# Shorter tails in the two-layer attention and conv kernel: the last attention unit's quotient, projection and residual, the first conv unit's matmul order, and the last conv unit's result buffer and residual add

A Trainium2 kernel in raw Bass, reviewed for correctness before it was run.

## The reference

~~~python
import numpy as np
import jax
import jax.numpy as jnp
def _softmax(x, axis=-1):
    return jax.nn.softmax(x, axis=axis)
def _gelu(x):
    return jax.nn.gelu(x, approximate=True)
def _silu(x):
    return jax.nn.silu(x)
def _sigmoid(x):
    return jax.nn.sigmoid(x)
def _layernorm(x, axis=-1, eps=1e-05):
    m = jnp.mean(x, axis=axis, keepdims=True)
    v = jnp.var(x, axis=axis, keepdims=True)
    return (x - m) / jnp.sqrt(v + eps)
def _scatter_add(tgt, idx, src, axis=0):
    return tgt.at[idx].add(src)
def _segment_sum(src, seg, n):
    return jax.ops.segment_sum(src, seg, n)
kernel_name = 'mk_conv_preact_d2_conv_nchw256_r2_909901'
def setup_inputs(seed: int=0):
    np.random.seed(seed)
    _w = jnp.asarray
    def _rec_inputs():
        import jax
        import jax.numpy as jnp
        _gk = jax.random.key(seed)
        x = -0.000125 + 0.9999 * jax.random.normal(jax.random.fold_in(_gk, 1), (2, 128, 128, 128), jnp.float32)
        return x
    x = _rec_inputs()
    def _L0_conv_setup():
        import jax, jax.numpy as jnp
        import numpy as np
        DIM = 128
        NUM_HEADS = 16
        WS = 8
        key = jax.random.key(seed)
        ks = jax.random.split(key, 6)
        B, C, H, W = (2, DIM, 128, 128)
        std = 1.0 / np.sqrt(C)
        x = jax.random.normal(ks[0], (B, C, H, W), dtype=jnp.float32)
        ac_w = jax.random.normal(ks[1], (C,), dtype=jnp.float32) * std
        ac_b = jax.random.normal(ks[2], (C,), dtype=jnp.float32) * 0.01
        qkv_w = jax.random.normal(ks[3], (3 * C, C), dtype=jnp.float32) * std
        proj_w = jax.random.normal(ks[4], (C, C), dtype=jnp.float32) * std
        proj_b = jax.random.normal(ks[5], (C,), dtype=jnp.float32) * 0.01
        return {'x': x, 'ac_w': ac_w, 'ac_b': ac_b, 'qkv_w': qkv_w, 'proj_w': proj_w, 'proj_b': proj_b}
    _L0_conv_all = _L0_conv_setup()
    _L0_conv_in = {k: v for k, v in _L0_conv_all.items() if k in ('ac_w', 'ac_b', 'qkv_w', 'proj_w', 'proj_b')}
    del _L0_conv_all
    def _L1_conv_setup():
        import jax, jax.numpy as jnp
        import numpy as np
        key = jax.random.key(seed)
        k1, k2, k3 = jax.random.split(key, 3)
        B, C, H, Wd = (16, 128, 56, 56)
        inp = jax.random.normal(k1, (B, C, H, Wd), dtype=jnp.float32)
        W = jax.random.normal(k2, (C, C, 3, 3), dtype=jnp.float32) / np.sqrt(C * 9)
        bias = jax.random.uniform(k3, (C, 1, 1), dtype=jnp.float32)
        return {'inp': inp, 'W': W, 'bias': bias}
    _L1_conv_all = _L1_conv_setup()
    _L1_conv_in = {k: v for k, v in _L1_conv_all.items() if k in ('W', 'bias')}
    del _L1_conv_all
    return {'x': x, 'L0_conv_ac_w': _L0_conv_in['ac_w'], 'L0_conv_ac_b': _L0_conv_in['ac_b'], 'L0_conv_qkv_w': _L0_conv_in['qkv_w'], 'L0_conv_proj_w': _L0_conv_in['proj_w'], 'L0_conv_proj_b': _L0_conv_in['proj_b'], 'L1_conv_W': _L1_conv_in['W'], 'L1_conv_bias': _L1_conv_in['bias']}
def reference(x, L0_conv_ac_w, L0_conv_ac_b, L0_conv_qkv_w, L0_conv_proj_w, L0_conv_proj_b, L1_conv_W, L1_conv_bias):
    import jax
    import jax.numpy as jnp
    def _L0_conv_ref(x, ac_w, ac_b, qkv_w, proj_w, proj_b):
        import jax, jax.numpy as jnp
        import numpy as np
        DIM = 128
        NUM_HEADS = 16
        WS = 8
        B, C, H, W = x.shape
        N = NUM_HEADS
        hd = C // N
        ws = WS
        scale = hd ** (-0.5)
        nh, nw = (H // ws, W // ws)
        g = (x * ac_w[None, :, None, None] + ac_b[None, :, None, None]) * x
        g = jnp.clip(g, 0.0, 6.0)
        qkv = jnp.einsum('bchw,dc->bdhw', g, qkv_w)
        qkv = qkv.reshape(B, 3, N, hd, nh, ws, nw, ws)
        qkv = qkv.transpose(1, 0, 4, 6, 2, 5, 7, 3).reshape(3, B * nh * nw, N, ws * ws, hd)
        q, k, v = (qkv[0], qkv[1], qkv[2])
        attn = jnp.einsum('wnqd,wnkd->wnqk', q, k) * scale
        attn = jax.nn.softmax(attn, axis=-1)
        o = jnp.einsum('wnqk,wnkd->wnqd', attn, v)
        o = o.reshape(B, nh, nw, N, ws, ws, hd)
        o = o.transpose(0, 3, 6, 1, 4, 2, 5).reshape(B, C, H, W)
        out = jnp.einsum('bchw,dc->bdhw', o, proj_w) + proj_b[None, :, None, None]
        return out
    def _L1_conv_ref(inp, W, bias):
        import jax, jax.numpy as jnp
        import numpy as np
        out = jax.lax.conv_general_dilated(inp, W, window_strides=(1, 1), padding=((1, 1), (1, 1)), dimension_numbers=('NCHW', 'OIHW', 'NCHW'))
        return out + bias[None]
    def _gn(v, G=32, eps=1e-05):
        B_, C_, H_, W_ = v.shape
        g = v.reshape(B_, G, C_ // G, H_, W_)
        m = jnp.mean(g, axis=(2, 3, 4), keepdims=True)
        s = jnp.var(g, axis=(2, 3, 4), keepdims=True)
        return ((g - m) / jnp.sqrt(s + eps)).reshape(v.shape)
    def _ln_c(v, eps=1e-06):
        m = jnp.mean(v, axis=1, keepdims=True)
        s = jnp.var(v, axis=1, keepdims=True)
        return (v - m) / jnp.sqrt(s + eps)
    def _ln_t(v, eps=1e-05):
        m = jnp.mean(v, axis=-1, keepdims=True)
        s = jnp.var(v, axis=-1, keepdims=True)
        return (v - m) / jnp.sqrt(s + eps)
    def _to_tokens(v):
        B_, C_, H_, W_ = v.shape
        return v.reshape(B_, C_, H_ * W_).transpose(0, 2, 1)
    def _from_tokens(t, like):
        B_, C_, H_, W_ = like.shape
        return t.transpose(0, 2, 1).reshape(B_, C_, H_, W_)
    x = x + _L0_conv_ref(_gn(x), L0_conv_ac_w, L0_conv_ac_b, L0_conv_qkv_w, L0_conv_proj_w, L0_conv_proj_b)
    x = x + _L1_conv_ref(_gn(x), L1_conv_W, L1_conv_bias)
    return x
_drawn_inputs = setup_inputs
def setup_inputs(seed=0):
    import zlib
    import numpy as np
    out = dict(_drawn_inputs(seed))
    spreads = {}
    factors = {'L0_conv_ac_b': 40.345, 'L0_conv_proj_b': 5.661}
    for name, (base, spread) in spreads.items():
        noise = np.random.default_rng([zlib.crc32(name.encode()), seed]).standard_normal(out[name].shape)
        drawn = base * np.exp(spread * noise) if base else spread * noise
        out[name] = jnp.asarray(drawn.astype(out[name].dtype))
    for name, factor in factors.items():
        out[name] = (out[name] * factor).astype(out[name].dtype)
    return out
~~~

## The kernel before

This version passed the check below.

Parts that the change does not touch are left out, as marked.

~~~python
from contextlib import ExitStack
import concourse.bass as bass
from concourse import mybir
F32 = mybir.dt.float32
F16 = mybir.dt.float16
ALU = mybir.AluOpType
ACT = mybir.ActivationFunctionType
AX = mybir.AxisListType
P = 128
BATCH = 2
C = 128
SIDE = 128
PIX = SIDE * SIDE
HEADS, HD, WS = 16, 8, 8
WIN = WS * WS
GROUPS, GC = 32, 4
EPS = 1e-5
UW = 8
UT = UW * WIN
UCOL = UW * WS
ACROSS = SIDE // UCOL
UNITS = PIX // UT
HR, HG, HJ = 2, 4, 2
PAIRS = UW // 2
EACH = UW // PAIRS
PARTS = 3
ROWS = HJ * HD * PARTS
HROWS = HD * PARTS
HP = HEADS // 2
VC = 4 * HD
HALF = 256
BUFS = 3
FIRST = 5
LAST = 3
G_MAX = 6.0
PAIR_MAX = 4096.0
QKV_SCALE = PAIR_MAX / (G_MAX * C)
CONV_SCALE = 256.0
TINY = 1e-12
CROWS = 8
CUNITS = SIDE // CROWS
XROWS = CROWS + 1
RING = 2 * CROWS + 2
OUTS = 2
WIDE = SIDE + 2
TAPS = 9
PLANES = 4
ROW_TAPS = 3
MATS = PLANES * ROW_TAPS
LOADS = 8
AHEAD = 8
W_AT = -4
SEAM_G = UNITS + 4
SIDE_T = 26
def build(nc, x, ac_w, ac_b, qkv_w, proj_w, proj_b, conv_w, conv_b, out):
    stackd = nc.dram_tensor("stack_scratch", [BUFS, 2, P, PARTS, UT], F16, kind="Internal").ap()
    ctx = ExitStack()
    with ctx:
        def sb(name, shape, dt=F32):
            return ctx.enter_context(nc.sbuf_tensor(name, shape, dt))
# ... lines 61 to 93 left out
        quot = [part(5632 + 2 * HALF * h, 2 * HALF) for h in range(2)]
        scaled = [quot[h][:, 0:HALF] for h in range(2)]
        near = [quot[h][:, HALF:2 * HALF] for h in range(2)]
        ahead = [part(6656 + e * 1024, 1024) for e in range(2)]
        cx = part(8960, XROWS * WIDE).rearrange("p (r c) -> p r c", r=XROWS)
        plane = [part(i * XROWS * (SIDE // 2), XROWS * (SIDE // 2)).rearrange("p (r c) -> p r c", r=XROWS) for i in range(PLANES)]
        x_both = part(2304, PLANES * RING * (SIDE // 2)).bitcast(F16).rearrange("p (k i r c) -> p k i r c", k=2, i=PLANES, r=RING)
        x_hi, x_lo = x_both[:, 0, :, :, :], x_both[:, 1, :, :, :]
        c_out = [part(6912 + i * 1024, 1024).rearrange("p (r c) -> p r c", r=CROWS) for i in range(OUTS)]
        raw_qkv = part(0, 384).rearrange("p (t c) -> p t c", t=3)
        raw_proj = part(384, 128)
        raw_conv = part(2048, C * TAPS).rearrange("p (i k) -> p i k", k=TAPS)
        mixed = part(3200, 2 * ROW_TAPS * C).rearrange("p (m k i) -> p m k i", m=2, k=ROW_TAPS)
        outer = part(5632, ROW_TAPS * C).rearrange("p (k i) -> p k i", k=ROW_TAPS)
        middle = part(6016, ROW_TAPS * C).rearrange("p (k i) -> p k i", k=ROW_TAPS)
        ones = work[0:2, 512:512 + P]
        ps = ctx.enter_context(nc.psum_tensor("ps", [P, 8, 512], F32))
        S_B, ST_B, PV_B, GA, GB = 0, 2, 4, 6, 7
        M_B = PV_B + 1
        NORM, SIDE_NORM, SIDE_SC = 0, ST_B, 12
        names = {}
        def sem(name, per=1):
            s = ctx.enter_context(nc.semaphore(name))
# ... lines 117 to 122 left out
        k_hi_done = sem("k_hi_done"); k_lo_done = sem("k_lo_done")
        v_out = sem("v_out", 4)
        q_sent = sem("q_sent", 32); k_sent = sem("k_sent", 32)
        q_in = sem("q_in", 64); k_in = sem("k_in", 32)
        s_done = sem("s_done", 4); max_done = sem("max_done", 4)
        mt_done = sem("mt_done"); m_hi_done = sem("m_hi_done"); m_lo_done = sem("m_lo_done")
        m_in = sem("m_in", 64)
        st_done = sem("st_done", 4); exp_done = sem("exp_done", 4); pv_done = sem("pv_done", 4)
        ln_done = sem("ln_done", 2); guess_done = sem("guess_done", 2)
        quot_out = sem("quot_out", 2); less_done = sem("less_done", 2); o_done = sem("o_done", 2)
        proj_done = sem("proj_done"); res_done = sem("res_done"); x1_done = sem("x1_done")
        bn_done = sem("bn_done")
        cx_done = sem("cx_done"); planes_done = sem("planes_done", PLANES)
        x_hi_done = sem("x_hi_done", PLANES); x_lo_done = sem("x_lo_done", PLANES); carried = sem("carried")
        conv_done = sem("conv_done", PLANES); base_out = sem("base_out", 2); ends_out = sem("ends_out"); sums_out = sem("sums_out")
        cadd_done = sem("cadd_done", 2)
        out_done = [sem(f"out_done{e}", 16) for e in range(2)]; next_in = sem("next_in", 16); side_in = [sem(f"side_in{e}", 16) for e in range(2)]; side_done = sem("side_done", 2)
        w_in = sem("w_in"); x_in = [sem(f"x_in{i}") for i in range(LOADS)]
        pool_set = sem("pool_set"); pe_step = sem("pe_step"); act_step = sem("act_step")
# ... lines 142 to 145 left out
        COUNTED = [n for n in names if n not in (
            "w_in pool_set pe_step act_step dve_step coef_ready pads_zero "
            "amax_done diag_done scaled_done aggr_done gmean_done dev_done gvar_done log_done root_done side_read weights_done mixed_done".split()) and not n.startswith("x_in")]
        def after(eng, s, unit, k=None):
            name = next(n for n, (h, _) in names.items() if h is s)
            per = names[name][1]
            eng.wait_ge(s, unit * per + (AHEAD * per + (per if k is None else k)))
        def pixels(u):
            return (u // ACROSS) * WS, (u % ACROSS) * UCOL
        def slot(d):
# ... lines 156 to 164 left out
        block = ctx.enter_context(nc.Block())
        def iterations(b, one, late=None, at=0):
            for i in range(0 if b else -FIRST, UNITS + LAST):
                if i == at and late:
# ... lines 169 to 183 left out
        def column(t, s):
            return cx[:, new_rows(t), s:s + SIDE - 1:2]
        def outputs(buf, s):
            return buf.rearrange("p r (c e) -> p (r c) e", e=2)[:, :, s]
        def halves(buf):
            return buf.rearrange("p r (c e) -> p e (r c)", e=2)
        def v_heads(c, e):
# ... lines 191 to 193 left out
        A_SLOPE, A_OFF, A_MEAN, C_SLOPE, C_OFF, C_MINUS = 0, 1, 2, 3, 4, 5
        S_QKV, S_CONV, R_QKV, R_CONV, R_EXP, R_RES, R_MINUS, R_EPS = 0, 1, 2, 3, 4, 5, 6, 8
        @block.sync
        def _(sp):
# ... lines 198 to 209 left out
            for b in range(BATCH):
# ... lines 211 to 257 left out
                def side_load(k):
                    after(sp, side_done, k - 2)
                    row = side_strip(k) * CROWS
                    sp.dma_start(ahead[k % 2].rearrange("p (r c) -> p r c", r=CROWS),
                                 x[1, :, row:row + CROWS, :]).then_inc(side_in[k % 2], 16)
                def refill(t):
                    after(sp, out_done[t % 2], t // 2)
                    after(sp, next_in, t - 1)
                    sp.dma_start(img[:, t * CROWS:t * CROWS + CROWS, :],
                                 x[1, :, t * CROWS:t * CROWS + CROWS, :]).then_inc(next_in, 16)
                if b == 0:
                    side_load(0)
# ... lines 270 to 272 left out
                iterations(b, one, late=(lambda: refill(CUNITS - 1)) if b else None, at=2)
                def conv_one(t, top, bottom):
                    n = t + b * CUNITS
                    more = b + 1 < BATCH
                    after(sp, cadd_done, n)
                    after(sp, out_done[n % 2], n // 2 - 1)
                    sp.dma_start(out[b, :, t * CROWS:t * CROWS + CROWS, :], img[:, t * CROWS:t * CROWS + CROWS, :]).then_inc(out_done[n % 2], 16)
                    if more and t:
                        refill(t - 1)
# ... lines 282 to 285 left out
        def _(pool):
            g = nc.gpsimd
            g.memset(ident[:, :], 0.0).then_inc(pool_set, 1)
            pool.wait_ge(pool_set, 1)
            g.memset(share[:, :], 1.0 / GC).then_inc(pool_set, 1)
            pool.wait_ge(pool_set, 2)
            g.memset(ones[:, :], 1.0).then_inc(pool_set, 1)
            pool.wait_ge(pool_set, 3)
            g.memset(m_all[:, 1, :, :], 0.0).then_inc(pool_set, 1)
            pool.wait_ge(pool_set, 4)
            g.affine_select(out=ident[:, :], in_=ident[:, :], compare_op=ALU.not_equal, fill=1.0,
                            base=0, pattern=[[-1, P]], channel_multiplier=1).then_inc(pool_set, 1)
            pool.wait_ge(pool_set, 5)
            sv = share[:, :].rearrange("p (a c) -> p a c", c=GC)
            g.affine_select(out=sv, in_=sv, compare_op=ALU.is_ge, fill=0.0,
                            base=0, pattern=[[-GC, GROUPS], [0, GC]], channel_multiplier=1).then_inc(pool_set, 1)
            pool.wait_ge(pool_set, 6)
            g.affine_select(out=sv, in_=sv, compare_op=ALU.is_ge, fill=0.0,
                            base=GC - 1, pattern=[[GC, GROUPS], [0, GC]], channel_multiplier=-1).then_inc(pool_set, 1)
            pool.wait_ge(pool_set, 7)
            pool.wait_ge(scaled_done, 1)
            g.memset(q_bd[:, :, :, :, :, :].bitcast(F32), 0.0).then_inc(pool_set, 1)
            pool.wait_ge(pool_set, 8)
            g.memset(k_pl[:, :, :, :], -PAIR_MAX).then_inc(pool_set, 1)
            pool.wait_ge(pool_set, 9)
            g.memset(v_ext[:, :, :, :, :, :], 0.0).then_inc(pool_set, 1)
            pool.wait_ge(pool_set, 10)
            g.memset(adds[:, :, :], 0.0).then_inc(pool_set, 1)
            pool.wait_ge(pool_set, 11)
            for j in range(HJ):
                for c in range(2):
                    at = 2 * HD * j + HD * c
                    g.memset(adds[64 * c:64 * c + 64, j, at:at + HD], 1.0).then_inc(pool_set, 1)
                    pool.wait_ge(pool_set, 12 + 2 * j + c)
            for b in range(BATCH):
                def quotient(d, h):
                    after(pool, quot_out, d, h + 1)
                    after(pool, proj_done, d - 1)
                    g.tensor_scalar(near[h], near[h], -2.0, None, ALU.add).then_inc(less_done, 1)
                    after(pool, less_done, d, h + 1)
                    g.tensor_tensor(o_n[:, HALF * h:HALF * h + HALF], near[h], scaled[h], ALU.mult).then_inc(o_done, 1)
                def weak_part(d):
                    after(pool, g_hi_done, d)
                    g.tensor_tensor(g_lo[:, slot(d), :], gated[:, 1, :], g_hi[:, slot(d), :], ALU.subtract).then_inc(g_lo_done, 1)
                def one(i, m, live):
                    n = i + b * UNITS
                    if live(-2):
                        quotient(n - 2, 1)
                    if live(3) and n + 3 != SEAM_G - 1:
                        weak_part(n + 3)
                    if live(-3):
                        row, col = pixels(i - 3)
                        here = img[:, bass.ds(row, WS), bass.ds(col, UCOL)]
                        after(pool, res_done, n - 3)
                        g.tensor_tensor(here, here, res.rearrange("p (r c) -> p r c", r=WS), ALU.add).then_inc(x1_done, 1)
                    if live(-1):
                        quotient(n - 1, 0)
                iterations(b, one)
                def residual(t, n):
                    c = c_out[n % OUTS].rearrange("p r (c e) -> p (r c) e", e=2)
                    x1 = img[:, t * CROWS:t * CROWS + CROWS, :].rearrange("p r (c e) -> p (r c) e", e=2)
                    after(pool, sums_out, n)
                    if t + 3 < CUNITS:
                        after(pool, planes_done, n + 3, 2)
                    g.tensor_tensor(x1[:, :, 0], c[:, :, 0], x1[:, :, 0], ALU.add).then_inc(cadd_done, 1)
                    if t + 3 < CUNITS:
                        after(pool, planes_done, n + 3, 4)
                    g.tensor_tensor(x1[:, :, 1], x1[:, :, 1], c[:, :, 1], ALU.subtract).then_inc(cadd_done, 1)
                def conv_one(t, top, bottom):
                    if top and b + 1 < BATCH:
                        weak_part(SEAM_G - 1)
                    residual(t, t + b * CUNITS)
                conv_units(conv_one)
        @block.scalar
        def _(act):
            a = nc.scalar
            for n in COUNTED:
                s, per = names[n]
                act.sem_inc(s, AHEAD * per)
            act.preload_act_table_set("natural_log_exp_and_others")
            def root(k, column, bank):
                act.wait_ge(gvar_done, k + 1)
                a.activation(sc[:, column + 5:column + 6], ps[:, bank + 1, 0:1], ACT.Ln, bias=ws[:, R_EPS:R_EPS + 1]).then_inc(log_done, 1)
                act.wait_ge(log_done, k + 1)
                a.activation(sc[:, column + 6:column + 7], sc[:, column + 5:column + 6], ACT.Exp, scale=-0.5).then_inc(root_done, 1)
            act.wait_ge(pe_step, 3)
            a.copy(w_hi[:, :, :], ps[:, 0, 0:3 * P].rearrange("p (t d) -> p t d", t=3)).then_inc(act_step, 1)
            act.wait_ge(pe_step, 4)
            a.copy(pw[:, :], ps[:, 1, 0:P]).then_inc(act_step, 1)
            for b in range(BATCH):
                if b == 0:
                    root(0, 0, NORM)
                def exps(d, p):
# ... lines 379 to 381 left out
                    a.activation(probs[h][:, p % 2, :], ps[:, ST_B:ST_B + 2, :].rearrange("p w t -> p (w t)"), ACT.Exp,
                                 scale=ws[:, R_EXP:R_EXP + 1]).then_inc(exp_done, 1)
                def guesses(d, h):
                    after(act, pv_done, d, 2 * h + 2)
                    after(act, quot_out, d - 1, h + 1)
                    a.activation(guess[h], ps[:, PV_B + h, HALF:2 * HALF], ACT.Ln).then_inc(ln_done, 1)
                    after(act, ln_done, d, h + 1)
                    a.activation(guess[h], guess[h], ACT.Exp, scale=-1.0).then_inc(guess_done, 1)
# ... lines 390 to 393 left out
                def strong_keys(d):
                    after(act, k_done, d)
                    after(act, k_sent, d - 1)
                    a.copy(qk[:, 2, :], ps[:, GB, :]).then_inc(k_hi_done, 1)
                def strong_queries(d):
                    after(act, q_done, d)
# ... lines 400 to 408 left out
                def strong_weights():
                    for j in range(MATS // 4):
                        act.wait_ge(pe_step, 5 + j)
                        a.copy(c_hi[:, 4 * j:4 * j + 4, :], ps[:, 2 + j, :].rearrange("p (t d) -> p t d", d=P)).then_inc(act_step, 1)
                def one(i, m, live):
                    n = i + b * UNITS
                    if live(-1):
                        exps(n - 1, 3)
                    if live(4):
                        strong_part(n + 4)
                    if live(-2):
                        after(act, proj_done, n - 2)
                        after(act, x1_done, n - 3)
                        a.activation(res.rearrange("p (y n x) -> p n y x", y=WS, n=UW),
                                     ps[:, GB, :].rearrange("p (n y x) -> p n y x", y=WS, n=UW), ACT.Identity,
                                     scale=ws[:, R_RES:R_RES + 1], bias=vecs[:, 2:3]).then_inc(res_done, 1)
                    if live(-1):
                        guesses(n - 1, 1)
                    if n == SIDE_T:
                        root(1, SIDE_SC, SIDE_NORM)
# ... lines 429 to 440 left out
                    if live(3):
                        strong_queries(n + 3)
                    if live(0):
                        exps(n, 2)
                        guesses(n, 0)
                iterations(b, one, late=None if b else strong_weights, at=W_AT + 2)
                root(2 + b, 0, NORM)
                def bases(n):
                    after(act, conv_done, n, 2)
                    after(act, cadd_done, n - OUTS)
                    for e, (col, bias) in enumerate(((R_CONV, vecs[:, 3:4]), (R_MINUS, cf[:, C_MINUS:C_MINUS + 1]))):
                        a.activation(outputs(c_out[n % OUTS], e), ps[:, PLANES * (n % 2) + 1, :], ACT.Identity,
                                     scale=ws[:, col:col + 1], bias=bias).then_inc(base_out, 1)
                def conv_one(t, top, bottom):
                    n = t + b * CUNITS
                    def normed(t, n):
                        after(act, planes_done, n - 1)
                        last = XROWS - (1 if t == CUNITS - 1 else 0)
                        r = slice(new_rows(t).start, last)
                        a.activation(cx[:, r, 1:1 + SIDE], img[:, t * CROWS + r.start:t * CROWS + r.stop, :],
                                     ACT.Identity, scale=cf[:, C_SLOPE:C_SLOPE + 1], bias=cf[:, C_OFF:C_OFF + 1]).then_inc(cx_done, 1)
                    def high(i, t, n):
                        after(act, planes_done, n, i + 1)
                        if t % 2 == 0:
                            after(act, conv_done, n - 1, i + 1)
                        elif t > 1:
                            after(act, carried, carries(b, t - 2))
                        a.copy(x_hi[:, i, ring_rows(t), :], plane[i][:, new_rows(t), :]).then_inc(x_hi_done, 1)
                    if top:
                        act.wait_ge(coef_ready, 7 + b)
# ... lines 471 to 485 left out
        def _(dve):
            v = nc.vector
            chain = [0]
            def link(ins):
                chain[0] += 1
                ins.then_inc(dve_step, 1)
                dve.wait_ge(dve_step, chain[0])
            dve.wait_ge(w_in, 16 * 8)
            v.tensor_reduce(am[:, 0:1], raw_qkv, AX.XY, ALU.max, apply_absolute_value=True).then_inc(amax_done, 1)
            v.tensor_reduce(am[:, 1:2], raw_conv, AX.XY, ALU.max, apply_absolute_value=True).then_inc(amax_done, 1)
            dve.wait_ge(pe_step, 1)
            link(v.tensor_reduce(am[0:2, 2:3], ps[0:2, 0, 0:P], AX.X, ALU.max))
            dve.wait_ge(pool_set, 5)
            v.tensor_scalar(am[0:2, 4:6], ident[0:2, 0:2], am[0:2, 2:3], None, ALU.mult).then_inc(diag_done, 1)
            dve.wait_ge(pe_step, 2)
            link(v.tensor_scalar(am[:, 6:8], ps[:, 0, 0:2], TINY, None, ALU.max))
# ... lines 502 to 507 left out
            link(v.tensor_scalar(ws[:, R_RES:R_RES + 1], ws[:, R_QKV:R_QKV + 1], -1.0, None, ALU.mult))
            v.tensor_scalar(raw_qkv, raw_qkv, ws[:, S_QKV:S_QKV + 1], None, ALU.mult).then_inc(scaled_done, 1)
            v.memset(ws[:, R_EPS:R_EPS + 1], EPS)
            v.tensor_scalar(cf[:, C_MINUS:C_MINUS + 1], vecs[:, 3:4], -1.0, None, ALU.mult)
# ... lines 512 to 526 left out
            for i in range(UNITS):
                if i == 2:
                    dve.wait_ge(act_step, 1)
                    link(v.tensor_tensor(w_lo[:, :, :], ps[:, 0, 0:3 * P].rearrange("p (t d) -> p t d", d=P), w_hi[:, :, :], ALU.subtract))
                dve.wait_ge(x_in[i * LOADS // UNITS], 16)
                stats = v.bn_stats(st[:, i, :], flat[:, i * UT:(i + 1) * UT])
            link(stats)
            def gather(column, stats):
                v.bn_aggr(sc[:, column:column + 2], stats[:, :, :].rearrange("p u s -> p (u s)")).then_inc(aggr_done, 1)
            def spread(k, column, bank):
                mean, var, gm, dev, t0 = (sc[:, column + j:column + j + 1] for j in (0, 1, 2, 3, 7))
                dve.wait_ge(gmean_done, k + 1)
                link(v.tensor_tensor(t0, mean, ps[:, bank, 0:1], ALU.subtract))
                v.scalar_tensor_tensor(out=dev, in0=t0, scalar=t0, in1=var, op0=ALU.mult, op1=ALU.add).then_inc(dev_done, 1)
                link(v.tensor_copy(gm, ps[:, bank, 0:1]))
                return gm
# ... lines 543 to 549 left out
            def affine(k, column, gv):
# ... lines 551 to 554 left out
                link(v.scalar_tensor_tensor(out=t1, in0=t0, scalar=gm, in1=vecs[:, 1:2], op0=ALU.mult, op1=ALU.subtract))
                v.tensor_tensor(cf[:, A_SLOPE:A_SLOPE + 1], t0, r, ALU.mult).then_inc(coef_ready, 1)
                v.tensor_scalar(cf[:, A_OFF:A_OFF + 1], t1, r, -1.0, ALU.mult, ALU.mult).then_inc(coef_ready, 1)
            for b in range(BATCH):
                if b == 0:
# ... lines 560 to 569 left out
                def sloped(d):
# ... lines 571 to 573 left out
                    v.tensor_scalar(pixel_order, image_part(d), cf[:, A_SLOPE:A_SLOPE + 1], cf[:, A_OFF:A_OFF + 1],
                                    ALU.mult, ALU.add).then_inc(aff_done, 1)
                def multiplied(d):
                    after(dve, aff_done, d)
                    v.scalar_tensor_tensor(out=pixel_order, in0=image_part(d), scalar=cf[:, A_MEAN:A_MEAN + 1], in1=pixel_order,
                                           op0=ALU.subtract, op1=ALU.mult).then_inc(gpre_done, 1)
                def clamped(d):
                    after(dve, gpre_done, d)
# ... lines 582 to 585 left out
                def weak_queries(d):
                    after(dve, q_hi_done, d)
                    v.tensor_tensor(qk[:, 0, :], ps[:, GA, :], qk[:, 1, :], ALU.subtract).then_inc(q_lo_done, 1)
                def weak_keys(d):
                    after(dve, k_hi_done, d)
                    v.tensor_tensor(qk[:, 3, :], ps[:, GB, :], qk[:, 2, :], ALU.subtract).then_inc(k_lo_done, 1)
                def scale(d, h):
                    after(dve, guess_done, d, h + 1)
                    after(dve, o_done, d - 1, h + 1)
                    v.tensor_tensor(quot[h].rearrange("p (s t) -> p s t", s=2), ps[:, PV_B + h, :].rearrange("p (s t) -> p s t", s=2),
                                    guess[h].unsqueeze(1).broadcast_to([P, 2, HALF]), ALU.mult).then_inc(quot_out, 1)
                def side_half(k):
                    after(dve, side_in[(k // 2) % 2], k // 4)
                    v.bn_stats(side_st[:, k, :], ahead[(k // 2) % 2][:, 512 * (k % 2):512 * (k % 2) + 512]).then_inc(side_done, 1)
                def row_max(d, p):
                    after(dve, s_done, d, p + 1)
                    if p == 0:
                        after(dve, mt_done, d - 1)
                    v.tensor_reduce(m_all[:, 0, :, p],
                                    ps[:, S_B:S_B + 2, :].rearrange("p r (a k) -> p (r a) k", k=WIN), AX.X,
                                    ALU.max).then_inc(max_done, 1)
                def one(i, m, live):
                    n = i + b * UNITS
                    if b == 0 and i == W_AT + 3:
                        weak_weights()
                    if live(5) and n + 5 != SEAM_G:
                        sloped(n + 5)
                    if live(1):
                        row_max(n + 1, 2)
                    if live(-1):
                        scale(n - 1, 1)
                    if n == SIDE_T:
                        spread(1, SIDE_SC, SIDE_NORM)
                    if live(1):
                        row_max(n + 1, 3)
                    if n == SIDE_T:
                        dve.wait_ge(log_done, 2)
                        link(v.tensor_copy(sc[:, SIDE_SC + 4:SIDE_SC + 5], ps[:, SIDE_NORM + 1, 0:1]))
                        v.tensor_copy(sc[:, SIDE_SC + 3:SIDE_SC + 4], sc[:, SIDE_SC + 4:SIDE_SC + 5]).then_inc(side_read, 1)
                    if live(5) and n + 5 != SEAM_G:
                        multiplied(n + 5)
                    if live(1):
                        after(dve, m_hi_done, n + 1)
                        v.scalar_tensor_tensor(out=m_pair[:, 1, :], in0=ps[0:PAIRS * HEADS, M_B, 0:P], scalar=1.0 / PAIR_MAX,
                                               in1=m_pair[:, 0, :], op0=ALU.mult, op1=ALU.subtract).then_inc(m_lo_done, 1)
                    if live(3):
                        weak_queries(n + 3)
                        weak_keys(n + 3)
                    if live(2):
                        row_max(n + 2, 0)
                    if live(-3):
                        row, col = pixels(i - 3)
                        after(dve, x1_done, n - 3)
                        v.bn_stats(st[:, i - 3, :],
                                   img[:, bass.ds(row, WS), bass.ds(col, UCOL)]).then_inc(bn_done, 1)
                    if live(5) and n + 5 != SEAM_G:
                        clamped(n + 5)
                    if live(0):
                        scale(n, 0)
                    if live(2):
                        row_max(n + 2, 1)
# ... lines 647 to 660 left out
                slope_of(2 + b, 0, ps[:, NORM + 1, 0:1], slope)
                v.tensor_scalar(cf[:, C_OFF:C_OFF + 1], gm, slope, -1.0, ALU.mult, ALU.mult).then_inc(coef_ready, 1)
                dve.wait_ge(coef_ready, 7 + b)
                for side in (0, WIDE - 1):
                    v.memset(cx[:, :, side:side + 1], 0.0).then_inc(pads_zero, 1)
                v.memset(x_both[:, :, :, 0, :].rearrange("p k i c -> p (k i) c"), 0.0).then_inc(pads_zero, 1)
                dve.wait_ge(pads_zero, 4 * b + 3)
                def ends(n):
                    bank = PLANES * (n % 2)
                    after(dve, base_out, n)
                    after(dve, conv_done, n)
                    c = halves(c_out[n % OUTS])
                    v.scalar_tensor_tensor(out=c, in0=ps[:, bank:bank + PLANES:PLANES - 1, :], scalar=ws[:, R_CONV:R_CONV + 1], in1=c,
                                           op0=ALU.mult, op1=ALU.add).then_inc(ends_out, 1)
                def middle_sums(n):
                    after(dve, ends_out, n)
                    c = halves(c_out[n % OUTS])
                    v.scalar_tensor_tensor(out=c, in0=ps[:, PLANES * (n % 2) + 2, :].unsqueeze(1).broadcast_to([P, 2, 512]),
                                           scalar=ws[:, R_CONV:R_CONV + 1], in1=c, op0=ALU.mult, op1=ALU.add).then_inc(sums_out, 1)
                def sums(n):
                    ends(n)
                    middle_sums(n)
                def conv_one(t, top, bottom):
                    n = t + b * CUNITS
                    def plane_of(i, t, n):
                        after(dve, cx_done, n)
# ... lines 687 to 693 left out
                    def low(i, t, n):
                        after(dve, x_hi_done, n, i + 1)
                        v.tensor_tensor(x_lo[:, i, ring_rows(t), :], plane[i][:, new_rows(t), :], x_hi[:, i, ring_rows(t), :],
                                        ALU.subtract).then_inc(x_lo_done, 1)
                    def carry(n):
                        after(dve, conv_done, n - 1)
# ... lines 700 to 721 left out
                        low(1, t + 1, n + 1)
                        plane_of(3, t + 1, n + 1)
                    if not top:
                        middle_sums(n - 1)
                    if not bottom:
                        low(2, t + 1, n + 1)
                        low(3, t + 1, n + 1)
                    if bottom:
                        sums(n)
                    if more and t == 8:
                        sloped(SEAM_G)
                        multiplied(SEAM_G)
                        clamped(SEAM_G)
                conv_units(conv_one)
        @block.tensor
        def _(pe):
            t_ = nc.tensor
            pe.wait_ge(pool_set, 7)
            pe.wait_ge(amax_done, 2)
            t_.transpose(ps[0:2, 0, 0:P], am[:, 0:2], ident[:, :]).then_inc(pe_step, 1)
            pe.wait_ge(diag_done, 1)
            t_.matmul(ps[:, 0, 0:2], ones[:, :], am[0:2, 4:6], start=True, stop=True).then_inc(pe_step, 1)
            pe.wait_ge(scaled_done, 1)
            for k in range(3):
                mm = t_.transpose(ps[:, 0, k * P:(k + 1) * P], raw_qkv[:, k, :], ident[:, :])
            mm.then_inc(pe_step, 1)
            mm = t_.transpose(ps[:, 1, 0:P], raw_proj, ident[:, :])
            mm.then_inc(pe_step, 1)
            def turned_weights():
                pe.wait_ge(mixed_done, 2)
                for q in range(MATS):
# ... lines 753 to 755 left out
                    if q % 4 == 3:
                        mm.then_inc(pe_step, 1)
            def norm_mean(k, column=0, bank=NORM):
                pe.wait_ge(aggr_done, k + 1)
                t_.matmul(ps[:, bank, 0:1], share[:, :], sc[:, column:column + 1], start=True, stop=True).then_inc(gmean_done, 1)
            def norm_variance(k, column=0, bank=NORM):
                pe.wait_ge(dev_done, k + 1)
                t_.matmul(ps[:, bank + 1, 0:1], share[:, :], sc[:, column + 3:column + 4], start=True, stop=True).then_inc(gvar_done, 1)
            def three(o, lhs_hi, lhs_lo, rhs_hi, rhs_lo, first=True, last=True):
                t_.matmul(o, lhs_hi, rhs_hi, start=first, stop=False)
                t_.matmul(o, lhs_lo, rhs_hi, start=False, stop=False)
# ... lines 767 to 770 left out
            for b in range(BATCH):
                def project(which, bank, md, event):
                    three(ps[:, bank, :], w_hi[:, which, :], w_lo[:, which, :],
                          g_hi[:, md, :], g_lo[:, md, :]).then_inc(event, 1)
                def v_rows(md):
                    r_hi, r_lo = (r[:, 2, :].rearrange("p (k c x) -> p c k x", c=2, x=HJ * HD) for r in (w_hi, w_lo))
                    for a in range(PAIRS):
                        tok = slice(a * P, a * P + P)
                        l_hi, l_lo = g_hi[:, md, tok], g_lo[:, md, tok]
                        for k, (lhs, rhs) in enumerate(((l_hi, r_hi), (l_lo, r_hi), (l_hi, r_lo))):
                            mm = t_.matmul(ps[:, GA, tok], lhs, rhs, start=(k == 0), stop=(k == 2))
                    mm.then_inc(v_done, 1)
                def scores(d, md, p):
                    after(pe, max_done, d, p)
                    for g in range(HG):
                        for j in range(HJ):
                            for w in range(EACH):
                                tok = slice((EACH * p + w) * WIN, (EACH * p + w + 1) * WIN)
                                at = g * P + j * WIN
                                for r in range(HR):
                                    rows = slice(64 * r, 64 * r + ROWS)
                                    mm = t_.matmul(ps[64 * w:64 * w + 64, S_B + r, at:at + WIN],
                                                   q_bd[rows, md, r, g, j, tok], k_pl[rows, md, g, tok],
                                                   start=True, stop=True)
                    mm.then_inc(s_done, 1)
                def scores_t(d, md, p):
                    after(pe, exp_done, d, p)
# ... lines 798 to 833 left out
                def one(i, m, live):
# ... lines 835 to 892 left out
                        scores_t(n, m, 3)
                        if live(1):
                            after(pe, m_lo_done, n + 1)
                        weigh(n, m, 2)
                    if live(-1):
                        if live(3):
                            after(pe, k_lo_done, n + 3)
                        else:
                            after(pe, res_done, n - 2)
                        after(pe, o_done, n - 1)
                        t_.matmul(ps[:, GB, :], pw[:, :], o_n, start=True, stop=True).then_inc(proj_done, 1)
                    if live(2):
                        scores(n + 2, (m + 2) % BUFS, 1)
                iterations(b, one, late=None if b else turned_weights, at=W_AT + 2)
                norm_mean(2 + b)
                norm_variance(2 + b)
                def conv_one(t, top, bottom):
                    n = t + b * CUNITS
                    for i in range(PLANES):
                        bank = PLANES * (n % 2) + i
                        after(pe, x_lo_done, n, i + 1)
                        if i == 0 and t and t % 2 == 0:
                            after(pe, carried, carries(b, t - 1))
                        after(pe, (ends_out, base_out, sums_out, ends_out)[i], n - 2)
                        for k in range(ROW_TAPS):
                            q = i * ROW_TAPS + k
                            rows = slice(CROWS * (t % 2) + k, CROWS * (t % 2) + k + CROWS)
                            mm = three(ps[:, bank, :], c_hi[:, q, :], c_lo[:, q, :], x_hi[:, i, rows, :], x_lo[:, i, rows, :],
                                       first=(k == 0), last=(k == ROW_TAPS - 1))
                        mm.then_inc(conv_done, 1)
                conv_units(conv_one)
_INS = ["x", "L0_conv_ac_w", "L0_conv_ac_b", "L0_conv_qkv_w", "L0_conv_proj_w", "L0_conv_proj_b",
        "L1_conv_W", "L1_conv_bias"]
_OUT = ((2, 128, 128, 128), "float32")
def kernel(**inputs):
# ... lines 928 to 933 left out
    for name in _INS:
        a = _np.ascontiguousarray(inputs[name])
        arrays[f"in_{name}_dram"] = a
        args.append(nc.dram_tensor(f"in_{name}_dram", a.shape, _mybir.dt.from_np(a.dtype), kind="ExternalInput").ap())
    shape, dtype = _OUT
    args.append(nc.dram_tensor("out_0_dram", shape, _mybir.dt.from_np(_np.dtype(dtype)), kind="ExternalOutput").ap())
# ... lines 940 to 943 left out
~~~

## The change

The change shortens the serial chains at the end of each attention pass and around the conv pass. For the last attention unit, DVE takes over the second quotient half and the residual, ScalarE adds the projection bias to the image early, and PE projects each half straight into pixel order. The first conv unit starts its matmuls on the strong planes before the weak ones arrive. The very last conv unit gets its own result buffer in the idle `v_ext`, and DVE instead of Pool adds it to the image.

~~~diff
--- before.py
+++ after.py
@@ -99,8 +99,11 @@
         plane = [part(i * XROWS * (SIDE // 2), XROWS * (SIDE // 2)).rearrange("p (r c) -> p r c", r=XROWS) for i in range(PLANES)]
         x_both = part(2304, PLANES * RING * (SIDE // 2)).bitcast(F16).rearrange("p (k i r c) -> p k i r c", k=2, i=PLANES, r=RING)
         x_hi, x_lo = x_both[:, 0, :, :, :], x_both[:, 1, :, :, :]
         c_out = [part(6912 + i * 1024, 1024).rearrange("p (r c) -> p r c", r=CROWS) for i in range(OUTS)]
+        c_last = v_ext[:, :, :, :, :, :].rearrange("p b n k s y -> p (b n k s y)")[:, 0:1024].rearrange("p (r c) -> p r c", r=CROWS)
+        def result(n):
+            return c_last if n == BATCH * CUNITS - 1 else c_out[n % OUTS]
         raw_qkv = part(0, 384).rearrange("p (t c) -> p t c", t=3)
         raw_proj = part(384, 128)
         raw_conv = part(2048, C * TAPS).rearrange("p (i k) -> p i k", k=TAPS)
         mixed = part(3200, 2 * ROW_TAPS * C).rearrange("p (m k i) -> p m k i", m=2, k=ROW_TAPS)
@@ -128,9 +131,9 @@
         mt_done = sem("mt_done"); m_hi_done = sem("m_hi_done"); m_lo_done = sem("m_lo_done")
         m_in = sem("m_in", 64)
         st_done = sem("st_done", 4); exp_done = sem("exp_done", 4); pv_done = sem("pv_done", 4)
         ln_done = sem("ln_done", 2); guess_done = sem("guess_done", 2)
-        quot_out = sem("quot_out", 2); less_done = sem("less_done", 2); o_done = sem("o_done", 2)
+        quot_out = sem("quot_out", 2); less_done = sem("less_done", 2); o_done = sem("o_done", 2); last_o_done = sem("last_o_done")
         proj_done = sem("proj_done"); res_done = sem("res_done"); x1_done = sem("x1_done")
         bn_done = sem("bn_done")
         cx_done = sem("cx_done"); planes_done = sem("planes_done", PLANES)
         x_hi_done = sem("x_hi_done", PLANES); x_lo_done = sem("x_lo_done", PLANES); carried = sem("carried")
@@ -328,13 +331,18 @@
                     after(pool, g_hi_done, d)
                     g.tensor_tensor(g_lo[:, slot(d), :], gated[:, 1, :], g_hi[:, slot(d), :], ALU.subtract).then_inc(g_lo_done, 1)
                 def one(i, m, live):
                     n = i + b * UNITS
-                    if live(-2):
+                    if live(-2) and i - 2 != UNITS - 1:
                         quotient(n - 2, 1)
+                    elif live(-2):
+                        pool.sem_inc(less_done, 1)
                     if live(3) and n + 3 != SEAM_G - 1:
                         weak_part(n + 3)
-                    if live(-3):
+                    if live(-3) and i - 3 == UNITS - 1:
+                        after(pool, proj_done, n - 3)
+                        pool.sem_inc(o_done, 1)
+                    elif live(-3):
                         row, col = pixels(i - 3)
                         here = img[:, bass.ds(row, WS), bass.ds(col, UCOL)]
                         after(pool, res_done, n - 3)
                         g.tensor_tensor(here, here, res.rearrange("p (r c) -> p r c", r=WS), ALU.add).then_inc(x1_done, 1)
@@ -353,9 +361,10 @@
                     g.tensor_tensor(x1[:, :, 1], x1[:, :, 1], c[:, :, 1], ALU.subtract).then_inc(cadd_done, 1)
                 def conv_one(t, top, bottom):
                     if top and b + 1 < BATCH:
                         weak_part(SEAM_G - 1)
-                    residual(t, t + b * CUNITS)
+                    if b + 1 < BATCH or not bottom:
+                        residual(t, t + b * CUNITS)
                 conv_units(conv_one)
         @block.scalar
         def _(act):
             a = nc.scalar
@@ -415,9 +424,14 @@
                     if live(-1):
                         exps(n - 1, 3)
                     if live(4):
                         strong_part(n + 4)
-                    if live(-2):
+                    if live(-2) and i - 2 == UNITS - 1:
+                        row, col = pixels(UNITS - 1)
+                        here = img[:, row:row + WS, col:col + UCOL]
+                        after(act, gpre_done, n - 2)
+                        a.activation(here, here, ACT.Identity, bias=vecs[:, 2:3]).then_inc(res_done, 1)
+                    elif live(-2):
                         after(act, proj_done, n - 2)
                         after(act, x1_done, n - 3)
                         a.activation(res.rearrange("p (y n x) -> p n y x", y=WS, n=UW),
                                      ps[:, GB, :].rearrange("p (n y x) -> p n y x", y=WS, n=UW), ACT.Identity,
@@ -446,11 +460,12 @@
                 iterations(b, one, late=None if b else strong_weights, at=W_AT + 2)
                 root(2 + b, 0, NORM)
                 def bases(n):
                     after(act, conv_done, n, 2)
-                    after(act, cadd_done, n - OUTS)
+                    if n < BATCH * CUNITS - 1:
+                        after(act, cadd_done, n - OUTS)
                     for e, (col, bias) in enumerate(((R_CONV, vecs[:, 3:4]), (R_MINUS, cf[:, C_MINUS:C_MINUS + 1]))):
-                        a.activation(outputs(c_out[n % OUTS], e), ps[:, PLANES * (n % 2) + 1, :], ACT.Identity,
+                        a.activation(outputs(result(n), e), ps[:, PLANES * (n % 2) + 1, :], ACT.Identity,
                                      scale=ws[:, col:col + 1], bias=bias).then_inc(base_out, 1)
                 def conv_one(t, top, bottom):
                     n = t + b * CUNITS
                     def normed(t, n):
@@ -593,8 +608,20 @@
                     after(dve, guess_done, d, h + 1)
                     after(dve, o_done, d - 1, h + 1)
                     v.tensor_tensor(quot[h].rearrange("p (s t) -> p s t", s=2), ps[:, PV_B + h, :].rearrange("p (s t) -> p s t", s=2),
                                     guess[h].unsqueeze(1).broadcast_to([P, 2, HALF]), ALU.mult).then_inc(quot_out, 1)
+                def last_quotient(d):
+                    after(dve, proj_done, d - 1)
+                    after(dve, quot_out, d)
+                    link(v.tensor_scalar(near[1], near[1], -2.0, None, ALU.add))
+                    v.tensor_tensor(o_n[:, HALF:2 * HALF], near[1], scaled[1], ALU.mult).then_inc(last_o_done, 1)
+                def last_residual(d):
+                    row, col = pixels(UNITS - 1)
+                    here = img[:, row:row + WS, col:col + UCOL]
+                    after(dve, res_done, d)
+                    after(dve, proj_done, d)
+                    v.scalar_tensor_tensor(out=here, in0=ps[:, GB, :].rearrange("p (y c) -> p y c", y=WS),
+                                           scalar=ws[:, R_RES:R_RES + 1], in1=here, op0=ALU.mult, op1=ALU.add).then_inc(x1_done, 1)
                 def side_half(k):
                     after(dve, side_in[(k // 2) % 2], k // 4)
                     v.bn_stats(side_st[:, k, :], ahead[(k // 2) % 2][:, 512 * (k % 2):512 * (k % 2) + 512]).then_inc(side_done, 1)
                 def row_max(d, p):
@@ -613,8 +640,10 @@
                     if live(1):
                         row_max(n + 1, 2)
                     if live(-1):
                         scale(n - 1, 1)
+                        if i - 1 == UNITS - 1:
+                            last_quotient(n - 1)
                     if n == SIDE_T:
                         spread(1, SIDE_SC, SIDE_NORM)
                     if live(1):
                         row_max(n + 1, 3)
@@ -633,8 +662,10 @@
                         weak_keys(n + 3)
                     if live(2):
                         row_max(n + 2, 0)
                     if live(-3):
+                        if i - 3 == UNITS - 1:
+                            last_residual(n - 3)
                         row, col = pixels(i - 3)
                         after(dve, x1_done, n - 3)
                         v.bn_stats(st[:, i - 3, :],
                                    img[:, bass.ds(row, WS), bass.ds(col, UCOL)]).then_inc(bn_done, 1)
@@ -668,14 +699,14 @@
                 def ends(n):
                     bank = PLANES * (n % 2)
                     after(dve, base_out, n)
                     after(dve, conv_done, n)
-                    c = halves(c_out[n % OUTS])
+                    c = halves(result(n))
                     v.scalar_tensor_tensor(out=c, in0=ps[:, bank:bank + PLANES:PLANES - 1, :], scalar=ws[:, R_CONV:R_CONV + 1], in1=c,
                                            op0=ALU.mult, op1=ALU.add).then_inc(ends_out, 1)
                 def middle_sums(n):
                     after(dve, ends_out, n)
-                    c = halves(c_out[n % OUTS])
+                    c = halves(result(n))
                     v.scalar_tensor_tensor(out=c, in0=ps[:, PLANES * (n % 2) + 2, :].unsqueeze(1).broadcast_to([P, 2, 512]),
                                            scalar=ws[:, R_CONV:R_CONV + 1], in1=c, op0=ALU.mult, op1=ALU.add).then_inc(sums_out, 1)
                 def sums(n):
                     ends(n)
@@ -727,8 +758,14 @@
                         low(2, t + 1, n + 1)
                         low(3, t + 1, n + 1)
                     if bottom:
                         sums(n)
+                        if not more:
+                            after(dve, sums_out, n)
+                            c = result(n).rearrange("p r (c e) -> p r c e", e=2)
+                            x1 = img[:, t * CROWS:t * CROWS + CROWS, :].rearrange("p r (c e) -> p r c e", e=2)
+                            for e, op in enumerate((ALU.add, ALU.subtract)):
+                                v.tensor_tensor(x1[:, :, :, e], x1[:, :, :, e], c[:, :, :, e], op).then_inc(cadd_done, 1)
                     if more and t == 8:
                         sloped(SEAM_G)
                         multiplied(SEAM_G)
                         clamped(SEAM_G)
@@ -898,10 +935,20 @@
                         if live(3):
                             after(pe, k_lo_done, n + 3)
                         else:
                             after(pe, res_done, n - 2)
-                        after(pe, o_done, n - 1)
-                        t_.matmul(ps[:, GB, :], pw[:, :], o_n, start=True, stop=True).then_inc(proj_done, 1)
+                        if i == UNITS:
+                            for h in range(2):
+                                if h == 0:
+                                    after(pe, o_done, n - 1, 1)
+                                else:
+                                    after(pe, last_o_done, b)
+                                to = ps[:, GB, :].rearrange("p (y n x) -> p n y x", y=WS, n=UW)[:, UW // 2 * h:UW // 2 * h + UW // 2]
+                                mm = t_.matmul(to, pw[:, :], o_n[:, HALF * h:HALF * h + HALF], start=True, stop=True)
+                            mm.then_inc(proj_done, 1)
+                        else:
+                            after(pe, o_done, n - 1)
+                            t_.matmul(ps[:, GB, :], pw[:, :], o_n, start=True, stop=True).then_inc(proj_done, 1)
                     if live(2):
                         scores(n + 2, (m + 2) % BUFS, 1)
                 iterations(b, one, late=None if b else turned_weights, at=W_AT + 2)
                 norm_mean(2 + b)
@@ -909,8 +956,21 @@
                 def conv_one(t, top, bottom):
                     n = t + b * CUNITS
                     for i in range(PLANES):
                         bank = PLANES * (n % 2) + i
+                        if top:
+                            after(pe, x_hi_done, n, i + 1)
+                            after(pe, (ends_out, base_out, sums_out, ends_out)[i], n - 2)
+                            for k in range(2 * ROW_TAPS):
+                                c = (c_hi, c_lo)[k // ROW_TAPS]
+                                t_.matmul(ps[:, bank, :], c[:, i * ROW_TAPS + k % ROW_TAPS, :],
+                                          x_hi[:, i, k % ROW_TAPS:k % ROW_TAPS + CROWS, :], start=(k == 0), stop=False)
+                            after(pe, x_lo_done, n, i + 1)
+                            for k in range(ROW_TAPS):
+                                mm = t_.matmul(ps[:, bank, :], c_hi[:, i * ROW_TAPS + k, :], x_lo[:, i, k:k + CROWS, :],
+                                               start=False, stop=(k == ROW_TAPS - 1))
+                            mm.then_inc(conv_done, 1)
+                            continue
                         after(pe, x_lo_done, n, i + 1)
                         if i == 0 and t and t % 2 == 0:
                             after(pe, carried, carries(b, t - 1))
                         after(pe, (ends_out, base_out, sums_out, ends_out)[i], n - 2)
~~~

## The check

The check is the build for the chip, then a run in the instruction-level simulator with its race detector on. The run must end, and the outputs must be finite and agree with the reference within bounds. The ways it can end:

A. it passes
B. a data race: two accesses to the same memory (SBUF, PSUM or DRAM) that nothing orders, a PSUM bank conflict among them
C. a semaphore race: a wait that different increments can meet, or an increment or clear that is not ordered with a wait and can change what the wait sees
D. deadlock or hang: instructions wait on each other for ever, whether the build finds the cycle, the simulator stops, or the run times out
E. NaN or inf turns up in an output or on the way
F. wrong values: finite, but they differ from the reference by more than the check allows
G. a read of memory that was never written or still holds another tile's data, or an access out of bounds
H. the build refuses the kernel: no space, an operand or instruction that the hardware rules do not allow, or a check of the builder such as low-precision accumulation
I. the chip stops the program with an error

## The review, before the run

`UNITS` is 32, `CUNITS` is 16 and `AHEAD` is 8. `after` waits for `unit*per + 8*per + per`, or for `+ k` in place of the last `per`.

**Last attention unit (d = 31, 63).**
- `less_done` and `o_done` keep two increments per unit. Pool's `sem_inc(less_done, 1)` follows its own wait on the first half. `sem_inc(o_done, 1)` follows `after(pool, proj_done, n - 3)`, so it cannot overtake the first half's increment.
- `last_o_done` rises once per batch and is waited as `b + 9`.
- `last_quotient` overwrites half of `o_n` after `proj_done(d-1)`. It reads `near[1]` after `quot_out(d)`, with `link` between its two steps. Safe.
- ScalarE writes `here` after `gpre_done(d)`, the last read of those pixels by the gating. DVE follows on `res_done` and `proj_done`. Safe.
- `x1_done` moves from Pool to DVE for one unit. DVE has already waited for `x1_done(d-1)` before the previous `bn_stats`. Pool's next increment follows `res_done(d+1)`, which ScalarE gives only after `x1_done(d)`. The increments are totally ordered.
- There is no wait cycle. PE at i=32 needs `last_o_done` from DVE at i=32, which needs `guess_done` from ScalarE at i=32 and `proj_done(30)` from PE at i=31.

**Projection layout.** `to` steps window 8, row 64, pixel 1, so `GB` holds pixel order, and `last_residual` reads it as `(y c)`. Both matmuls use `start=True` in one bank on disjoint columns and nothing accumulates later, so the cleared bits do no harm. Bank 7 is next written by the conv, behind `aggr_done`, which follows DVE's read. A flat 256-column operand into a three-dimensional output matches in element count.

**First conv unit.** The nine products per plane are the same set as in `three`. Pad rows and `c_lo` reach PE through DVE, `planes_done`, ScalarE and `x_hi_done`. Safe.

**`c_last`.** The last `v_ext` reads are PE matmuls issued before the conv, and `conv_done` orders ScalarE's write after them. `bases` fills all 1024 elements before they are read. The dtype and size of `v_ext` are not shown; fp32 is assumed.

**`cadd_done`, the least trusted place.** Pool increments it twice for each n = 0..30. DVE now adds the two for n = 31 with `.then_inc(cadd_done, 1)`. SP waits at 16 + 2n + 2:
- n=29 waits for 76
- n=30 waits for 78
- n=31 waits for 80

For these to be exact, DVE's pair must come after Pool's pair for n=30. DVE's chain at n=31 is `base_out`, `conv_done`, `ends_out`, `sums_out`; none of these comes from Pool.

The old link through ScalarE was `after(act, cadd_done, n - OUTS)`. It is now skipped by `if n < BATCH * CUNITS - 1`, and it only reached n=29 anyway. The latest Pool completion known to DVE is therefore `cadd_done(28)`, through `bases(30)`.

Pool's `residual(30)` waits on `sums_out(30)` and then runs beside DVE's whole n=31 chain. If Pool has finished 29, the count is 76. DVE's two make it 78, and SP's wait for n=30 passes while Pool still writes rows 112–119. The wait for n=29 can be met early in the same way.

By the clock Pool probably wins. Conv unit 31 has 36 matmuls of N=512, about 216 ns each by the Trainium skill's "TensorE: Matmul & The Clock Gate", so roughly 7.8 µs. The two Pool adds should take a few microseconds. Values would then come out right, but the order rests on time alone. A detector that asks which increments can satisfy a wait should object to two engines raising this counter unordered. A separate semaphore, as was made for `last_o_done`, or a DVE wait on `cadd_done(30)`, would close it.

The final value, 80, needs every increment, so the n=31 DMA itself is safe.

Chances: A 0.16, B 0.07, C 0.66, D 0.02, E 0.01, F 0.03, G 0.01, H 0.03, I 0.01

Forecast: C

## The result

The version failed with a semaphore race.

~~~text
SemaphoreRace: DVE (I-9471) increments semaphore 145:cadd_done from 78 to 79 and is not ordered after SP (I-1901)'s wait for it >= 76, which can be met by Pool (I-2974) (incremented it to 75), Pool (I-2975) (incremented it to 76) and also by Pool (I-2974) (incremented it to 75) and this update: on hardware the wait may pass after either.
~~~

## The repair

A later version passed the same check. Against the failing version:

~~~diff
--- before.py
+++ after.py
@@ -132,19 +132,19 @@
         m_in = sem("m_in", 64)
         st_done = sem("st_done", 4); exp_done = sem("exp_done", 4); pv_done = sem("pv_done", 4)
         ln_done = sem("ln_done", 2); guess_done = sem("guess_done", 2)
         quot_out = sem("quot_out", 2); less_done = sem("less_done", 2); o_done = sem("o_done", 2); last_o_done = sem("last_o_done")
         proj_done = sem("proj_done"); res_done = sem("res_done"); x1_done = sem("x1_done")
         bn_done = sem("bn_done")
         cx_done = sem("cx_done"); planes_done = sem("planes_done", PLANES)
         x_hi_done = sem("x_hi_done", PLANES); x_lo_done = sem("x_lo_done", PLANES); carried = sem("carried")
         conv_done = sem("conv_done", PLANES); base_out = sem("base_out", 2); ends_out = sem("ends_out"); sums_out = sem("sums_out")
-        cadd_done = sem("cadd_done", 2)
+        cadd_done = sem("cadd_done", 2); last_added = sem("last_added", 2)
         out_done = [sem(f"out_done{e}", 16) for e in range(2)]; next_in = sem("next_in", 16); side_in = [sem(f"side_in{e}", 16) for e in range(2)]; side_done = sem("side_done", 2)
         w_in = sem("w_in"); x_in = [sem(f"x_in{i}") for i in range(LOADS)]
         pool_set = sem("pool_set"); pe_step = sem("pe_step"); act_step = sem("act_step")
         dve_step = sem("dve_step"); coef_ready = sem("coef_ready"); pads_zero = sem("pads_zero")
         aggr_done = sem("aggr_done"); gmean_done = sem("gmean_done"); dev_done = sem("dev_done")
         gvar_done = sem("gvar_done"); log_done = sem("log_done"); root_done = sem("root_done"); side_read = sem("side_read")
         amax_done = sem("amax_done"); diag_done = sem("diag_done"); scaled_done = sem("scaled_done"); mixed_done = sem("mixed_done"); weights_done = sem("weights_done")
         COUNTED = [n for n in names if n not in (
             "w_in pool_set pe_step act_step dve_step coef_ready pads_zero "
@@ -271,19 +271,22 @@
                 if b == 0:
                     side_load(0)
                     side_load(1)
                 else:
                     onward(UNITS - 1, lambda lead: True)
                 iterations(b, one, late=(lambda: refill(CUNITS - 1)) if b else None, at=2)
                 def conv_one(t, top, bottom):
                     n = t + b * CUNITS
                     more = b + 1 < BATCH
-                    after(sp, cadd_done, n)
+                    if n == BATCH * CUNITS - 1:
+                        after(sp, last_added, 0)
+                    else:
+                        after(sp, cadd_done, n)
                     after(sp, out_done[n % 2], n // 2 - 1)
                     sp.dma_start(out[b, :, t * CROWS:t * CROWS + CROWS, :], img[:, t * CROWS:t * CROWS + CROWS, :]).then_inc(out_done[n % 2], 16)
                     if more and t:
                         refill(t - 1)
                 conv_units(conv_one)
             for e in range(2):
                 after(sp, out_done[e], BATCH * CUNITS // 2 - 1)
         @block.gpsimd
         def _(pool):
@@ -758,19 +761,19 @@
                         low(2, t + 1, n + 1)
                         low(3, t + 1, n + 1)
                     if bottom:
                         sums(n)
                         if not more:
                             after(dve, sums_out, n)
                             c = result(n).rearrange("p r (c e) -> p r c e", e=2)
                             x1 = img[:, t * CROWS:t * CROWS + CROWS, :].rearrange("p r (c e) -> p r c e", e=2)
                             for e, op in enumerate((ALU.add, ALU.subtract)):
-                                v.tensor_tensor(x1[:, :, :, e], x1[:, :, :, e], c[:, :, :, e], op).then_inc(cadd_done, 1)
+                                v.tensor_tensor(x1[:, :, :, e], x1[:, :, :, e], c[:, :, :, e], op).then_inc(last_added, 1)
                     if more and t == 8:
                         sloped(SEAM_G)
                         multiplied(SEAM_G)
                         clamped(SEAM_G)
                 conv_units(conv_one)
         @block.tensor
         def _(pe):
             t_ = nc.tensor
             pe.wait_ge(pool_set, 7)
~~~

## Which parts matter

Each of these was run through the same check:

- only the part of the repair at lines 141 to 141 (from `cadd_done = sem("cadd_done", 2)`) of the failing version: failed with a semaphore race, as before
- the repair without its part at lines 280 to 280 (from `after(sp, cadd_done, n)`) of the failing version: deadlocked ("DeadlockException: Deadlock detected! / simulate(): machine quiescent with 5 timeline(s) still parked — deadlock: /   core 0 I-1907: parked on SemWait { wait: SyncWait { sync_type: semaphore, id: 145, ant_name: Some("cadd_done"), wait_mode: sem_ge_imm, wait_value: Some(80), wait_reg: None }, receive_overhead_ns: 0 }")
- the repair without its part at lines 767 to 767 (from `v.tensor_tensor(x1[:, :, :, e], x1[:, :, :, e], c[:, :, :, e], op).the`) of the failing version: failed with a semaphore race, as before

## Why

The fault is that two engines raise `cadd_done` near the end of the run and nothing orders them. The line added on DVE is `v.tensor_tensor(x1[:, :, :, e], x1[:, :, :, e], c[:, :, :, e], op).then_inc(cadd_done, 1)`. Pool's `residual` still raises the same semaphore for every earlier conv unit.

The count works out as follows. `cadd_done` has `per` 2 and ScalarE adds 16 at the start. Pool adds two for each n, so n = 29 takes the count from 74 to 75 and 76, and n = 30 takes it to 78. SP's `after(sp, cadd_done, n)` waits for 2n + 18, which is 76 for n = 29 and 78 for n = 30. In the message, Pool's increments to 75 and 76 are therefore the two adds of n = 29, and the wait for 76 is the one before the output DMA of that unit.

DVE raises the semaphore for n = 31 after `base_out`, `conv_done`, `ends_out` and `sums_out`. None of these comes from Pool. ScalarE's `after(act, cadd_done, n - OUTS)` is skipped for n = 31, so the last Pool count that DVE inherits is n = 28, through `bases(30)`. DVE's increment may therefore stand in for Pool's second add of n = 29: Pool's 75 plus DVE's one also gives 76. That is the second way the message names.

In the simulated run DVE moved the count from 78 to 79, after both Pool pairs, so that run's timing was in the right order. The objection is that nothing guarantees it.

The repair has three parts that work together. It declares `last_added = sem("last_added", 2)`, makes DVE raise `last_added`, and makes SP wait with `after(sp, last_added, 0)` for n = 31 only. That wait is for 18. ScalarE's opening 16 and DVE's two are exactly 18, so only the full set meets it. `cadd_done` now ends at 78 and, after the opening increments, has Pool as its only writer. The waits for 76 and 78 can be met only by the opening 16 and Pool's own adds. This removes the second writer, so it is a cure and does not merely silence the check.

The runs of parts agree:
- With the declaration alone, the race remains.
- With DVE still raising `cadd_done`, the race remains.
- With SP left on `cadd_done`, the run deadlocks. In code order SP passes its n = 30 wait for 78 and then parks on `wait_value: Some(80)`. Pool's last increment is its second add for n = 30, which gives 78. DVE's two now go to `last_added`, so increments 79 and 80 exist nowhere.

The rest of the change stays as it was in the version that passed: the last attention unit, the split projection, the reordered first conv unit, `c_last` and the dropped ScalarE wait. None of these needed repair. Keeping the dropped wait would have ordered DVE after n = 29 only, and by the same count the wait for 78 would still have been open (not run). A DVE wait on `cadd_done` for n = 30 should also order the two engines (not run). The message reports only the wait for 76; whether the check would also have reported the one for 78 is not shown.

## On a chip

On a chip the output DMA of conv unit 29 or 30 could start while Pool is still adding into those rows of `img`, and stale values could reach DRAM. This needs Pool to fall behind DVE's whole chain for n = 31, which did not happen in the simulated run, and no run on a chip is shown. It rests on the code and the tool message.

## The review in hindsight

The review named the cause and chose the right letter. The deciding step was to list SP's waits as 76, 78 and 80, and then ask which Pool increment DVE could know about: "The latest Pool completion known to DVE is therefore `cadd_done(28)`, through `bases(30)`."

It worked its example on the wait for 78 and covered 76 in one sentence; the tool reported 76. It judged that the timing would probably favour Pool, and the message's 78 to 79 bears that out for the simulated run. Of its two suggested cures, the separate semaphore is the one the later version used; the DVE wait was not run.

The open point it recorded, the dtype and size of `v_ext`, did no harm: the version that passed keeps `c_last`.

## What to carry to other kernels

When the last trip of a loop moves to another engine, check every counting semaphore that the old engine raised. A wait for a count shows that a given increment has happened only if the count cannot be reached without it, so check whether the new engine's increments can stand in for the old engine's; ordering them after the old engine's last increment, or giving them a semaphore of their own, removes that second way. If a new semaphore is made, move both the increment and the wait: here moving only the increment left SP waiting for 80 on a semaphore that stops at 78. Look also at waits dropped in the same change, because they may have carried part of the order.
